# A change to a kernel

A Trainium2 kernel in raw Bass. Each change is traced through the code before it is run; then its result is given, and at the end why.

## The inputs

From the reference program:

~~~python
kernel_name = 'mk_xattn_ffn_d4_seqx_r8_6f2d93'
~~~

The reference program's inputs, by name, type and shape:

~~~text
x: float32 [1, 1024, 128]
ctx_1024: float32 [1, 6404, 128]
mask_BxSxS2_bf1: bool [1, 1024, 6404]
L0_xattn_Wq: float32 [128, 128]
L0_xattn_bq: float32 [128]
L0_xattn_Wk: float32 [128, 128]
L0_xattn_bk: float32 [128]
L0_xattn_Wv: float32 [128, 128]
L0_xattn_bv: float32 [128]
L0_xattn_Wo: float32 [128, 128]
L0_xattn_bo: float32 [128]
L0_ffn_w_gate: float32 [128, 8]
L0_ffn_c_fc: float32 [8, 128, 384]
L0_ffn_c_proj: float32 [8, 192, 128]
L1_xattn_W_q: float32 [128, 128]
L1_xattn_b_q: float32 [128]
L1_xattn_W_k: float32 [128, 128]
L1_xattn_b_k: float32 [128]
L1_xattn_W_v: float32 [128, 128]
L1_xattn_b_v: float32 [128]
L1_xattn_W_out: float32 [128, 128]
L1_xattn_b_out: float32 [128]
L1_ffn_norm_w: float32 [128]
L1_ffn_router_w: float32 [128, 8]
L1_ffn_w1: float32 [8, 128, 256]
L1_ffn_w3: float32 [8, 128, 256]
L1_ffn_w2: float32 [8, 256, 128]
L2_xattn_Wq: float32 [128, 128]
L2_xattn_Wk: float32 [128, 128]
L2_xattn_Wv: float32 [128, 128]
L2_xattn_Wo: float32 [128, 128]
L2_ffn_router_w: float32 [128, 8]
L2_ffn_router_b: float32 [8]
L2_ffn_expert_up: float32 [8, 512, 128]
L2_ffn_expert_down: float32 [8, 128, 512]
L3_xattn_W_q: float32 [128, 128]
L3_xattn_b_q: float32 [128]
L3_xattn_W_k: float32 [128, 128]
L3_xattn_b_k: float32 [128]
L3_xattn_W_v: float32 [128, 128]
L3_xattn_b_v: float32 [128]
L3_xattn_W_o: float32 [128, 128]
L3_xattn_b_o: float32 [128]
L3_ffn_Wr: float32 [8, 128]
L3_ffn_br: float32 [8]
L3_ffn_Wl1: float32 [8, 128, 512]
L3_ffn_bl1: float32 [8, 512]
L3_ffn_Wl2: float32 [8, 256, 128]
L3_ffn_bl2: float32 [8, 128]
L3_ffn_biases_N: float32 [8]
~~~

## The kernel

This version passes the check below. Parts that the changes do not touch are left out, as marked.

~~~python
import math
from collections import deque, namedtuple
from contextlib import ExitStack
import concourse.bass as bass
from concourse import mybir
ALU = mybir.AluOpType
ACT = mybir.ActivationFunctionType
AX = mybir.AxisListType
F32 = mybir.dt.float32
F16 = mybir.dt.float16
U32 = mybir.dt.uint32
U16 = mybir.dt.uint16
U8 = mybir.dt.uint8
I32 = mybir.dt.int32
P = 128
D = 128
T = 1024
NT = T // P
KEYS = 6404
HEADS, DH = 16, 8
HG = 4
NG = HEADS // HG
ROWS = P // HG
STACK = 3 * DH
QB = 512
QT = QB // P
KT = -(-KEYS // P)
CH = 512
NCH = -(-KEYS // CH)
# ... lines 30 to 37 left out
E = 8
# ... lines 39 to 41 left out
PIECES = QT * HG
RING = 6
HALF_QB = QB // 2
CTX_RING = 2
CTX_FIRST = 8
DVE_SPLITS = 4
FIRST_SPLITS = 4
W_RING = 6
W_LEN = 516
H_RING = 4
GELUS = 3
HID_RING = 2 * GELUS
ST = 2 * QB // P + E - 1
# ... lines 55 to 70 stand in the diff
PARTS = len(K_PIECES) + NDIF
FFN = [dict(fs=96, nk=2, gated=True, loops=1, alpha=1.0, beta=0.0),
       dict(fs=128, nk=2, gated=True, loops=2, alpha=1e-9, beta=1.0),
       dict(fs=128, nk=4, gated=False, loops=1, alpha=1.0, beta=0.0),
       dict(fs=128, nk=2, gated=True, loops=1, alpha=0.0, beta=1.0)]
# ... lines 76 to 79 left out
def exp_no(p, kt, half):
    return EXPS * p + 2 * kt + half
def values_of_exp(e):
    return e // EXPS, e % EXPS // 2
def piece_end(i):
    return KEYS if i == len(K_PIECES) - 1 else K_PIECES[i][1] * P
def frees(p, i):
# ... lines 87 to 94 stand in the diff
    return slice(c * CH, c * CH + chunk_of(c))
def difference(i):
# ... lines 97 to 124 stand in the diff
    return 2 if l else FIRST_SPLITS
def split_slot(l, n):
    return n % split_ring(l)
# ... lines 128 to 138 left out
def phase(p):
    return PHASES[p]
# ... lines 141 to 162 left out
def pass_before(u, lp):
    order = [x for v in range(8) for x in passes(v)]
# ... lines 165 to 170 left out
def weights_used(what, key):
    return ("down" if what == "wout" else "agc" if unit(key[0])[0] == 3 else "up"), key
def fetch_before(what, key):
    i = FETCHES.index((what, key))
    return weights_used(*FETCHES[i - W_RING]) if i >= W_RING else None
# ... lines 176 to 182 stand in the diff
def last_use(what, key):
    if what == "kv":
        return "vc" if key[2] else "kc", key[:2]
    if what == "up":
        return "agc" if FFN[unit(key[0])[0]]["gated"] else "upc", key
    return dict(score="exp", dif="relu", max="red", flipmax="finc", oT="norm", oflip="oflipc", oproj="resid", xT="xTc", logit="routea", count="slota",
# ... lines 189 to 191 left out
def in_pairs(s):
    if s.home:
        return s.home == "pair"
    what, key = s.what, s.key
    if what == "up":
        return not by_dve(*key[:2])
    return what in ("score", "dif") or what == "kv" and key[0] < 3 or what == "qproj" and key[0] in (-2, -1, 0, 1, 2, 5)
def raises(s):
    l = s.key[0] // 2 if s.what.startswith("route") else 0
# ... lines 201 to 207 stand in the diff
            "slotc": 4, "slotd": 4, "routed": 3 if l else 5 + unit(s.key[0])[1] if s.what == "routed" else 3, "bqs": 2, "mflag": 2}.get(s.what, 1)
class Order:
    def __init__(self, steps):
        self.steps = steps
        self.count, self.where, self.wslot = {}, {}, {}
        self.pair, self.before_pair = {}, {}
# ... lines 214 to 216 left out
        for s in steps:
# ... lines 218 to 242 left out
            if (s.what, s.key) in held:
                k = held.pop((s.what, s.key))
                idle.append((self.bank[k], (s.what, s.key)))
    @staticmethod
    def more(s):
        if s.what == "kload":
            return 4 * (s.key[1] == len(K_PIECES) - 1)
        return {("wffn", 1): 1, ("wffn", 2): 1, ("wffn", 3): 2}.get((s.what, s.key[0]), 0) - (s.what == "wffn")
# ... lines 251 to 256 stand in the diff
            return f"d_ctx{s.key[1] % ctx_ring(s.key[0])}"
        if s.what in ("xload", "yget"):
            return f"d_{s.what}{s.key[2]}"
        if s.what in ("win", "wout"):
# ... lines 261 to 267 left out
    def sem(self, what, *key):
        return self.where[what, key][:2] if (what, key) in self.where else (None, 0)
    def before(self, what, *key):
        name, n, k = self.where[what, key]
        return n - k
def kv_steps(l):
    out = []
    for c in range(NCH):
# ... lines 276 to 282 stand in the diff
        out += [Step("SP", "kput", (l, n)) for n in new]
    return out
def norm_steps(u, tag):
    out = []
    if tag in ("f", "a"):
        out += [Step("DVE", "sum", (u, tag)), Step("DVE", "mean", (u, tag)), Step("POOL", "center", (u, tag))]
# ... lines 289 to 299 left out
    by = "DVE" if by_dve(u, lp) or l == 3 else "ACT"
# ... lines 301 to 380 left out
    return [s._replace(home="pair") if s.what == "up" else s for s in finish_steps(7)]
HOLD = dict(
    PE=dict(score=0.216, av=0.853, up=0.89, down=0.45, kv=0.858, qproj=0.858, oproj=0.89, logit=0.79, oT=0.39, xT=0.39, gT=0.39, oflip=0.39, bias=0.6, flipmax=0.39,
            cwT=0.34, count=0.5),
    ACT=dict(exp=0.905, relu=0.905, drain=0.48, qsplit=1.33, kc=0.59, rexp=0.14, msum=1.45, gelu=0.5, tanh=0.29),
    DVE=dict(red=0.607, both=0.615, norm=0.21, rden=0.17, fina=0.26, finb=0.11, mean=0.1, routea=0.2, routeb=0.3, routee=0.56, routef=0.34, routeg=0.34,
             routeh=0.33, routej=0.2, routek=0.17, routel=0.3, routec=0.9, routed=0.5, ysum=0.85, bqs=0.27, b2s=0.1, kc=0.67, slota=0.45, slotb=0.45,
             slotc=0.6, slotd=0.6, gatea=0.36, gateb=0.36, yc=0.21, qsplit=1.23),
    POOL=dict(gatea=0.65, gateb=1.45, ksplit=1.82, fill=0.56, zcopy=0.56, var=0.16, rstd=1.0, square=1.0, scale=1.0, center=1.0, win=1.3, wout=1.3,
              scat=5.2, yget=5.2, rexp=0.3),
    SP={})
# ... lines 392 to 395 left out
def steps_before(s):
    w, key = s.what, s.key
# ... lines 398 to 422 left out
    if w == "fill":
        p, = key
# ... lines 425 to 443 stand in the diff
    if w == "wattn":
        return [(x, (2 * (key[0] - 3) + 1, NG - 1)) for x in ("qproj", "qsplit")]
    if w == "wo":
        return [("resid", (2 * (key[0] - 2) + 1,))]
    if w == "wffn":
# ... lines 449 to 455 left out
    last = FFN[l]["loops"] - 1
    if w in ("bvadd", "boadd", "oflip", "oflipc", "oproj", "resid", "zcopy", "zadd"):
        return dict(bvadd=[("norm", (end_of(u),)), ("wo", (l,))], boadd=[("wo", (l,))],
                    oflip=[("xTc", (u - 1, "a")), ("bvadd", (u,)), ("norm", (end_of(u),))], oflipc=[("oflip", key)],
                    oproj=[("oflipc", key), ("wo", (l,))], resid=[("oproj", key), ("boadd", key)], zcopy=[("scale", (u, "f"))],
                    zadd=[("ysum", (u, last, 1))])[w]
# ... lines 462 to 489 left out
    before = pass_before(u, lp)
# ... lines 491 to 524 left out
    def __init__(self, items, at=0):
        self.items, self.at = items, at
# ... lines 527 to 537 left out
class Plan:
    def __init__(self, units):
        self.before = {}
        self.units = units
        self.first, self.last = NG * units[0], NG * units[-1] + NG - 1
        phases = range(self.first, self.last + 1)
        self.after = [p + 1 for p in phases if p + 1 < 32 and softmax(phase(p + 1)[0])]
# ... lines 545 to 579 left out
        self.single, self.both, self.difs = [deque(), deque()], [deque(), deque()], deque()
# ... lines 581 to 600 left out
    def finished(self, s, t):
# ... lines 602 to 605 left out
        if k in self.holds:
            kind, i = self.holds.pop(k)
# ... lines 608 to 611 left out
    def engines(self):
        more = True
        while more:
            more = False
            for e in ("ACT", "DVE", "POOL", "SP"):
                while self.free[e] <= self.t:
# ... lines 618 to 639 left out
                    more = True
# ... lines 641 to 689 left out
        elif 2 in self.ring:
# ... lines 691 to 705 left out
    def lag(self, i):
# ... lines 707 to 712 left out
        p, kt, half = self.scores[0] if self.scores else (self.last + 1, 0, 0)
        return p * KT + kt - self.paced.get((q[0].what, q[0].key), 0)
    def ahead(self):
        if self.p is None or not self.scores:
            return 1.0
        p, kt, half = self.scores[0]
        return self.p - 1 - p + (self.issued + 2 * self.begun) / (self.singles + 2 * len(self.difs) + 2 * self.begun) - (kt + 3) / KT
    def placed_at(self, s):
        if s.what in ("up", "kv", "qproj"):
# ... lines 722 to 730 left out
    def choose(self):
# ... lines 732 to 741 left out
        if self.scores:
            p, kt, half = self.scores[0]
# ... lines 744 to 754 left out
        dif = None
        if self.p is not None and self.difs and not self.both[0] and not self.both[1]:
            d = Step("PE", "dif", (self.p, self.difs[0]))
            used = [self.done.get(x, 1e9) for x in steps_before(Step("ACT", "relu", d.key))[1:] if x in self.todo]
            if self.issued >= self.singles * self.begun // (len(self.difs) + self.begun) and max(used, default=0.0) <= self.t + 0.4 and self.can(d):
                dif = d
        if dif and (score is None or self.prefer_dif()):
            half = DIFS[dif.key[1]][1]
# ... lines 763 to 874 left out
        assert not self.scores and not self.avs and self.p is None and not any(q for x in self.heads.values() for q in x)
# ... lines 876 to 908 left out
def opening_steps():
    out = []
    def queries(u, at):
# ... lines 912 to 914 left out
        for s in finish_steps(u):
            at += gaps[s.what]
            out.append((at, s))
    queries(-2, 0)
    queries(-1, 50)
    out.extend((0 if c < 4 else 1, Step("SP", "ctx", (0, c))) for c in range(CTX_FIRST))
# ... lines 921 to 929 stand in the diff
        out += [(at + 2, Step("SP", "kput", (0, n))) for n in new]
        if c % 2 or c == NCH - 1:
# ... lines 932 to 953 stand in the diff
    def __init__(self, engine, sem):
        self.engine, self.sem, self.seen = engine, sem, {}
    def wait_ge(self, name, n):
        if n > self.seen.get(name, 0):
            self.engine.wait_ge(self.sem[name], n)
            self.seen[name] = n
class Chain:
    def __init__(self, engine, sem, n=0):
        self.engine, self.sem, self.n, self.first = engine, sem, n, n
# ... lines 963 to 969 left out
def build(nc, A, out):
    ctx = ExitStack()
    with ctx:
        def sb(name, shape, dt=F32):
            return ctx.enter_context(nc.sbuf_tensor(name, shape, dt))
        pe, act, dve, pool, sp = nc.tensor, nc.scalar, nc.vector, nc.gpsimd, nc.sync
# ... lines 976 to 985 left out
        K = [sb(n, [P, KW + NDIF * CH], F16) for n in ("KA", "KB")]
        above = sb("above", [P, 2, CH])
        V = [sb("VA", [P, KT, HEADS, VC]), sb("VB", [P, KT, HEADS, VC])]
        ctxc = sb("ctxc", [P, CTX_RING, CH])
        Qst = sb("Qst", [P, NG, T], F16)
        QP = [sb(f"QP{i}", [P, QB], F16) for i in range(3)]
# ... lines 992 to 1008 left out
        Wq = [sb(f"Wq{i}", [P, NG, P]) for i in range(2)]
        Wk = [sb(f"Wk{i}", [P, P]) for i in range(2)]
        Wv = [sb(f"Wv{i}", [P, P]) for i in range(2)]
        bqr = [sb(f"bqr{i}", [P, NG]) for i in range(2)]
        bk = [sb(f"bk{i}", [P, 1]) for i in range(2)]
# ... lines 1014 to 1020 stand in the diff
        normw = sb("normw", [P, D])
        b2 = b2d = normw[0:E, :]
# ... lines 1023 to 1043 left out
        xslot, yslot = (nc.dram_tensor(n, [SLOTS, D], F32, kind="Internal").ap() for n in ("xslot", "yslot"))
        idx = sb("idx", [P, QT, E], U32)
        r1 = sb("r1", [P, 3, QT])
        msum = sb("msum", [P, PIECES])
        mflag = sb("mflag", [P, 2])
        mcount = sb("mcount", [P, 1], I32)
# ... lines 1050 to 1065 left out
        row_u8 = slots[:].bitcast(U8)[:, 0:KEYS]
        vmean = gates[:, 2560:2560 + D]
        bigI = gates[:, 2560 + D:2560 + D + P // 2].bitcast(F16)
        gamma, beta = (cst[:, i:i + 1] for i in range(2))
        LEAST = -3.0e38
# ... lines 1071 to 1077 stand in the diff
        cleared = range(min(h.num for h in sem.values()), max(h.num for h in sem.values()) + 1)
        assert len(cleared) == len(sem)
        d_const = ctx.enter_context(nc.semaphore("d_const"))
        made = ctx.enter_context(nc.semaphore("made"))
        consts = 0
        def rows(h):
            return slice(ROWS * h, ROWS * h + ROWS)
# ... lines 1085 to 1101 left out
        def pair_of(o, what, *key):
            i = 2 * o.pair[what, key]
            return S[:, i:i + 2, :] if i < 4 else MX[:, 0:2, :]
        def bank_of(o, what, *key):
# ... lines 1106 to 1111 stand in the diff
        def values(o, l, c):
            bank, kts = bank_of(o, "kv", l, c, 1), tiles_of(c)
            for part in ([t for t in kts if keys_of(t) == P], [t for t in kts if keys_of(t) < P]):
# ... lines 1115 to 1126 left out
        def tensor(o):
# ... lines 1128 to 1138 left out
            for s in o.of("PE"):
                if s.what == "score":
                    p, kt, half = s.key
                    l, b, g = phase(p)
                    pair_free("score", p, kt, half)
                    pair = pair_of(o, "score", p, kt, half)
# ... lines 1145 to 1149 left out
                    for i, (a, e) in enumerate(K_PIECES):
                        if kt == a:
                            own.wait_ge(*o.sem("kload", p, i))
                    if kt == LAST:
                        own.wait_ge(*o.sem("krows", 1))
                    if kt == LAST:
                        pe.matmul(pair[:, 0, :], Kleft[p % 2][:], QP[p % 3][:], start=True, stop=True).then_inc(sem["score"], 1)
# ... lines 1157 to 1161 left out
                elif s.what == "av":
                    p, kt, i = s.key
                    l, b, g = phase(p)
                    cols = slice(0 if s.home == "whole" else i * HALF_QB, (i + 1) * HALF_QB)
# ... lines 1166 to 1169 left out
                    for h in range(HG):
                        if kt == LAST:
                            v, at = Vleft[l % 2][:, g * HG + h, :], prob[:, e % RING, cols]
                        else:
                            v, at = V[l % 2][:, kt, g * HG + h, :], prob[:, (e + h // 2) % RING, h % 2 * QB + cols.start:h % 2 * QB + cols.stop]
                        last = pe.matmul(AV[ROWS * h:ROWS * h + VC, cols], v, at, start=kt == 0, stop=kt == LAST)
                    last.then_inc(sem["av"], 1)
                elif s.what == "dif":
                    p, d = s.key
                    qt, half, i = DIFS[d]
                    own.wait_ge(*o.sem("krows", p))
# ... lines 1181 to 1191 stand in the diff
                    qt, c, h = ITEMS[i]
                    bank = bank_free("max", p, i)
                    own.wait_ge(*o.sem("fill", p))
                    own.wait_ge(*o.sem("kload", p, c // 2))
                    pe.matmul(bank[:, 0:chunk_of(c)], QP[p % 3][rows(h), qt * P:(qt + 1) * P], K[p % 2][rows(h), chunk(c)],
# ... lines 1197 to 1204 left out
                elif s.what == "mcount":
                    bank = bank_free("mcount")
                    own.wait_ge(*o.sem("mflag"))
                    own.wait_ge(*o.sem("rest", 0))
                    pe.matmul(bank[:, 0:1], ones[:], mflag[:, 1:2], start=True, stop=True).then_inc(sem["bgP"], 1)
# ... lines 1210 to 1228 left out
                    own.wait_ge(*o.sem("wo", l))
# ... lines 1230 to 1246 left out
                    own.wait_ge(*o.sem("wffn", l))
# ... lines 1248 to 1267 left out
                    own.wait_ge(*o.sem("xload", u, lp, i))
# ... lines 1269 to 1276 left out
                    own.wait_ge(*o.sem("win", u, lp, j))
# ... lines 1278 to 1286 left out
                    own.wait_ge(*o.sem("wout", u, lp, j))
# ... lines 1288 to 1304 left out
                    own.wait_ge(*o.sem("wattn", l))
# ... lines 1306 to 1310 left out
                    own.wait_ge(*o.sem("wattn", l))
                    own.wait_ge(*o.sem("ctx", l, c))
# ... lines 1313 to 1324 left out
        def scalar(o):
            own = Waiter(act, sem)
            for s in o.of("ACT"):
                if s.what == "exp":
                    p, kt, half = s.key
                    l = phase(p)[0]
                    e = exp_no(p, kt, half)
                    own.wait_ge(*o.sem("score", p, kt, half))
                    own.wait_ge(*o.sem("av", *values_of_exp(e - RING), 1))
                    pair = pair_of(o, "score", p, kt, half)
# ... lines 1335 to 1338 left out
                elif s.what == "relu":
                    p, d = s.key
                    own.wait_ge(*o.sem("dif", p, d))
                    if dif_before(p, d):
                        q, before = dif_before(p, d)
# ... lines 1344 to 1350 stand in the diff
                    piece = mstage[:, i % 2, 0:MASK_N]
                    act.activation(piece, piece, ACT.Copy, accum_out=msum[:, i:i + 1]).then_inc(sem["bgA"], 1)
                elif s.what == "drain":
# ... lines 1354 to 1356 left out
                    act.activation(oS[:], AV[:], ACT.Copy).then_inc(sem["bgA"], 1)
                elif s.what == "oflipc":
                    own.wait_ge(*o.sem("oflip", *s.key))
                    act.activation(xnT[:], bank_of(o, "oflip", *s.key), ACT.Copy).then_inc(sem["bgA"], 1)
                elif s.what == "xTc":
                    own.wait_ge(*o.sem("xT", *s.key))
                    act.activation(xnT[:], bank_of(o, "xT", *s.key), ACT.Copy).then_inc(sem["bgA"], 1)
                elif s.what == "rexp":
                    own.wait_ge(*o.sem("routeh", *s.key))
                    act.activation(t2[:], t1[:], ACT.Exp).then_inc(sem["bgA"], 1)
                elif s.what == "cwTc":
                    u, lp = s.key
                    own.wait_ge(*o.sem("cwT", u, lp))
                    act.activation(cwT, bank_of(o, "cwT", u, lp)[0:E, :], ACT.Copy).then_inc(sem["bgA"], 1)
                elif s.what == "gTc":
# ... lines 1372 to 1374 left out
                    act.activation(xgT[:, 4 * i * P:4 * i * P + n], bank_of(o, "gT", u, lp, i)[:, 0:n], ACT.Copy).then_inc(sem["bgA"], 1)
                elif s.what == "agc":
# ... lines 1377 to 1380 left out
                    act.activation(ag[0:fs, j % 2, :], bank_of(o, "up", u, lp, j)[0:fs, :], ACT.Copy).then_inc(sem["bgA"], 1)
                elif s.what == "tanh":
# ... lines 1383 to 1386 left out
                    act.activation(tb[0:fs, j % 2, :], ag[0:fs, j % 2, 0:2 * P], ACT.Tanh, scale=0.5).then_inc(sem["bgA"], 1)
                elif s.what == "upc":
# ... lines 1389 to 1391 left out
                    act.activation(hid[:, j % HID_RING, :], bank_of(o, "up", u, lp, j), ACT.Copy).then_inc(sem["bgA"], 1)
                elif s.what == "gelu":
# ... lines 1394 to 1396 left out
                    act.activation(h, h, ACT.Gelu).then_inc(sem["bgA"], 1)
                elif s.what == "qsplit":
# ... lines 1399 to 1402 left out
                    own.wait_ge(*o.sem("bqs", l))
                    act.activation(q16[:, g, :], bank, ACT.Identity, bias=bq[l % 2][:, 1, g:g + 1], scale=gamma)
                    act.activation(q32[:, g, :], bank, ACT.Identity, bias=bq[l % 2][:, 0, g:g + 1], scale=beta).then_inc(sem["bgA"], 1)
                elif s.what == "kc":
# ... lines 1407 to 1413 stand in the diff
                    own.wait_ge(*o.sem("kv", l, c, 1))
                    for dst, src in values(o, l, c):
                        last = act.activation(dst, src, ACT.Copy)
                    last.then_inc(sem["bgA"], 1)
        def vector(o):
            own = Waiter(dve, sem)
            full = [P, QT, E]
            for s in o.of("DVE"):
                if s.what == "red":
                    p, i = s.key
                    qt, c, h = ITEMS[i]
                    own.wait_ge(*o.sem("max", p, i))
                    own.wait_ge(*o.sem("fina", maxima_before(p)))
                    bank, part = bank_of(o, "max", p, i)[:, 0:chunk_of(c)], mpart[:, qt, h, column_of(i):column_of(i) + 1]
                    if not is_both(i):
# ... lines 1429 to 1435 stand in the diff
                    dve.tensor_reduce(mm[:], mpart[:, :, :, DIFS_IN[s.key[0]]:], AX.X, ALU.max).then_inc(sem["bgV"], 1)
                elif s.what == "finb":
                    own.wait_ge(*o.sem("fina", *s.key))
                    own.wait_ge(*o.sem("flipmax", maxima_before(s.key[0])))
                    dve.tensor_scalar(Mx[:, :, :, M_ROW], mm[:], -1.0 / M_SCALE, None, ALU.mult).then_inc(sem["bgV"], 1)
                elif s.what == "finc":
                    p, = s.key
                    own.wait_ge(*o.sem("flipmax", p))
                    dve.tensor_tensor(QP[p % 3][:], QP[p % 3][:], bank_of(o, "flipmax", p), ALU.add).then_inc(sem["red"], 1)
                elif s.what == "mflag":
                    before = o.before("mflag")
                    own.wait_ge(*o.sem("msum", PIECES - 1))
                    dve.tensor_reduce(mflag[:, 0:1], msum[:], AX.X, ALU.min).then_inc(sem["bgV"], 1)
                    dve.wait_ge(sem["bgV"], before + 1)
                    dve.tensor_scalar(mflag[:, 1:2], mflag[:, 0:1], 257.0 * MASK_N, None, ALU.is_ge).then_inc(sem["bgV"], 1)
                elif s.what == "mread":
                    own.wait_ge(*o.sem("mcount"))
                    dve.tensor_copy(mcount[:], bank_of(o, "mcount")[:, 0:1]).then_inc(sem["bgV"], 1)
# ... lines 1454 to 1505 left out
                        own.wait_ge(*o.sem("wffn", l))
# ... lines 1507 to 1560 left out
                elif s.what == "slota":
# ... lines 1562 to 1565 left out
                    more = tmp[:, 0:4 * E].rearrange("p (e i) -> p e i", i=4)
# ... lines 1567 to 1632 left out
                elif s.what == "gateb":
                    u, lp, j = s.key
                    fs = FFN[unit(u)[0]]["fs"]
                    own.wait_ge(*o.sem("gatea", u, lp, j))
                    own.wait_ge(*o.sem("down", u, lp, j - H_RING))
# ... lines 1638 to 1644 stand in the diff
                    own.wait_ge(*o.sem("kc", l, 2 * c + 1 if pair else c))
                    if pair:
                        own.wait_ge(*o.sem("ksplit", l, n - 1))
                        dve.tensor_tensor(k, k, kb32[:, 1, :], ALU.subtract).then_inc(sem["bgV"], 1)
                        before += 1
                        dve.wait_ge(sem["bgV"], before)
                    if n >= FIRST_SPLITS:
                        own.wait_ge(*o.sem("kput", l, n - FIRST_SPLITS))
                    dve.tensor_copy(hi, k).then_inc(sem["bgV"], 1)
                    dve.wait_ge(sem["bgV"], before + 1)
                    dve.tensor_tensor(lo, k, hi, ALU.subtract).then_inc(sem["bgV"], 1)
                elif s.what == "kc":
# ... lines 1657 to 1663 stand in the diff
                    own.wait_ge(*o.sem("kv", l, c, 1))
                    for dst, src in values(o, l, c):
                        last = dve.tensor_copy(dst, src)
# ... lines 1667 to 1688 left out
                elif s.what == "qsplit":
# ... lines 1690 to 1693 left out
                    own.wait_ge(*o.sem("bqs", l))
# ... lines 1695 to 1703 left out
                    own.wait_ge(*o.sem("yget", u, lp, c))
# ... lines 1705 to 1717 left out
                    own.wait_ge(*(o.sem("wattn", l) if l > 1 else o.sem("rest", 0)))
# ... lines 1719 to 1721 left out
                    own.wait_ge(*o.sem("wffn", 3))
                    dve.tensor_scalar(b2d, b2, 2.0, None, ALU.mult).then_inc(sem["bgV"], 1)
        def gpsimd(o):
            own = Waiter(pool, sem)
            full = [P, QT, D]
            for s in o.of("POOL"):
# ... lines 1728 to 1737 left out
                    own.wait_ge(*o.sem("wo", l))
# ... lines 1739 to 1744 left out
                    own.wait_ge(*o.sem("wo", l))
# ... lines 1746 to 1776 left out
                    own.wait_ge(*o.sem("wffn", 1))
# ... lines 1778 to 1793 left out
                            own.wait_ge(*o.sem("xload", *pass_before(u, lp), i))
# ... lines 1795 to 1797 left out
                elif s.what in ("win", "wout"):
# ... lines 1799 to 1805 left out
                    at = bass.IndirectOffsetOnAxis(ap=widx[:, j:j + 1], axis=0)
                    pool.indirect_dma_start(W[:, w, 0:n], None, A[f"{s.what}{unit(u)[0]}"], at).then_inc(sem[f"d_w{w}"], 16)
                elif s.what == "yget":
                    u, lp, c = s.key
                    own.wait_ge(*o.sem("slotc", u, lp))
                    own.wait_ge(*o.sem("yput", u, lp, len(FOURS) - 1))
                    for t in range(QT):
                        at = bass.IndirectOffsetOnAxis(ap=slot[:, QT * c + t:QT * c + t + 1], axis=0)
                        pool.indirect_dma_start(y12[:, QT * c + t, :], None, yslot, at).then_inc(sem[f"d_yget{c}"], 16)
# ... lines 1815 to 1821 left out
                elif s.what == "gateb":
# ... lines 1823 to 1828 left out
                    pool.wait_ge(sem["bgG"], o.before("gateb", u, lp, j) + 1)
# ... lines 1830 to 1833 left out
                elif s.what == "qadd":
                    u, g = s.key
                    own.wait_ge(*o.sem("qsplit", u, g))
# ... lines 1837 to 1843 stand in the diff
                    before = o.before("ksplit", l, n)
                    own.wait_ge(*o.sem("kc", l, 2 * c + 1 if pair else c))
                    if pair:
                        own.wait_ge(*o.sem("ksplit", l, n - 1))
                        pool.tensor_tensor(k, k, kb32[:, 1, 0:w], ALU.subtract).then_inc(sem["bgG"], 1)
# ... lines 1849 to 1855 stand in the diff
                    pool.wait_ge(sem["bgG"], before + 1)
                    pool.tensor_tensor(lo[:, 0:w], k, hi[:, 0:w], ALU.subtract).then_inc(sem["bgG"], 1)
        def wattn(l, done, queue=sp):
            for dst, src in ((bqr, "bq"), (bk, "bk"), (Wk, "Wk"), (Wv, "Wv"), (Wq, "Wq")):
                queue.dma_start(dst[l % 2][:], A[f"{src}{l}"]).then_inc(done, 16)
        def wo(l, done):
            sp.dma_start(Wo[l % 2][:], A[f"Wo{l}"]).then_inc(done, 16)
            sp.dma_start(bvo[l % 2][:], A[f"bvo{l}"].partition_broadcast(P)).then_inc(done, 16)
        def sync(o):
            own = Waiter(sp, sem)
            for s in o.of("SP"):
                if s.what == "kload":
                    p, i = s.key
# ... lines 1869 to 1876 stand in the diff
                        rows_in = slice(ROWS * h, ROWS * h + STACK)
# ... lines 1878 to 1887 stand in the diff
                    for dst, src in ((upper, A["upper"]), (ones, A["ones"])):
                        sp.dma_start(dst[:], src).then_inc(sem["d_rest"], 16)
                    for dst, src in ((iota, A["iota"]), (fours, A["fours"]), (lower, A["lower"]), (tile_no, A["tile_no"])):
                        sp.dma_start(dst[:], src.partition_broadcast(P)).then_inc(sem["d_rest"], 16)
                    sp.dma_start(row_no[:], A["row_no"]).then_inc(sem["d_rest"], 16)
                elif s.what == "mload":
                    i, = s.key
                    if i >= 2:
                        own.wait_ge(*o.sem("msum", i - 2))
                    flat = A["mask"].rearrange("(p r) k -> p (r k)", p=P)
                    sp.dma_start(mstage[:, i % 2, 0:MASK_N].bitcast(U8), flat[:, 2 * i * MASK_N:2 * (i + 1) * MASK_N]).then_inc(
                        sem[f"d_mask{i % 2}"], 16)
                elif s.what == "ctx":
                    l, c = s.key
                    own.wait_ge(*(o.sem("kv", l, c - ctx_ring(l), 1) if c >= ctx_ring(l) else o.sem("kv", l - 1, NCH - 1, 1)))
# ... lines 1903 to 1909 stand in the diff
                    own.wait_ge(*o.sem("ksplit", l, n))
                    for part, src in enumerate((hi, hi, lo)):
                        dst = kst[l % 2, :, :, DH * part:DH * part + DH, cols].rearrange("g h r k -> (g h) r k")
                        sp.dma_start(dst, src[:, 0:w]).then_inc(sem[f"d_kput{split_slot(l, n)}"], 16)
                elif s.what == "xload":
                    u, lp, i = s.key
                    own.wait_ge(*o.sem("scat", u, lp, 1))
                    own.wait_ge(*o.sem("qadd", u - 1, NG - 1))
                    if pass_before(u, lp):
                        own.wait_ge(*o.sem("yput", *pass_before(u, lp), len(FOURS) - 1))
                    four = slice(FOURS[i][0], FOURS[i][-1] + 1)
                    sp.dma_start(xg[:, four, :], xslot.rearrange("(j p) d -> p j d", p=P)[:, four, :]).then_inc(sem[f"d_xload{i}"], 16)
                elif s.what == "yput":
# ... lines 1923 to 1925 left out
                    sp.dma_start(yslot.rearrange("(j p) d -> p j d", p=P)[:, four, :], xg[:, four, :]).then_inc(sem["d_yput"], 16)
                elif s.what == "zero":
                    sp.dma_start(xslot, A["zero"]).then_inc(sem["d_zero"], 16)
                elif s.what == "wattn":
                    l, = s.key
                    own.wait_ge(*o.sem("qproj", 2 * (l - 3) + 1, NG - 1))
                    own.wait_ge(*o.sem("qsplit", 2 * (l - 3) + 1, NG - 1))
                    wattn(l, sem["d_wattn"])
                elif s.what == "wo":
                    l, = s.key
                    own.wait_ge(*o.sem("resid", 2 * (l - 2) + 1))
                    wo(l, sem["d_wo"])
# ... lines 1938 to 1941 left out
                    done = sem["d_wffn"]
# ... lines 1943 to 1952 left out
                    sp.dma_start(out.rearrange("(t p) d -> p t d", p=P)[:, tiles(b), :], xs[:, tiles(b), :]).then_inc(sem["d_out"], 16)
# ... lines 1954 to 1985 left out
                    sp.wait_ge(sem["msum"], t)
# ... lines 1987 to 1991 left out
                dve.tensor_reduce(rowany[:, t:t + 1], row_u8, AX.X, ALU.max).then_inc(sem["msum"], 1)
            dve.wait_ge(sem["msum"], NT)
# ... lines 1994 to 2067 left out
            pe.wait_ge(sem["bgA"], 1)
# ... lines 2069 to 2080 left out
            act.activation(oS[:], AV[:], ACT.Copy).then_inc(sem["bgA"], 1)
# ... lines 2082 to 2095 left out
            last.then_inc(sem["rest"], 1)
# ... lines 2097 to 2099 left out
            dve.wait_ge(sem["rest"], 1)
# ... lines 2101 to 2131 left out
        def clear_left(i):
            rows = 3 + i * (1 + HG)
# ... lines 2134 to 2176 left out
def _layout(i):
# ... lines 2178 to 2190 left out
    for l, (pre, ns) in enumerate(names):
        wq, bq, wk, bk, wv, bv, wo, bo = (np.zeros(D, f) if n == "-" else np.asarray(i[pre + n]) for n in ns.split())
# ... lines 2193 to 2248 left out
~~~

## The check

Each version is built for the chip and then run in the instruction-level simulator with its race detector on. The run must end, and the outputs must be finite and agree with the reference within bounds. A version can fail by a data race, a semaphore race, a deadlock, NaN or inf, wrong values, a read of memory that it has not written, or a refusal by the build. The simulator fills memory that was never written with NaN and refuses most reads of bytes that still belong to an earlier tile.

## Change 1, to the kernel above

~~~diff
--- before.py
+++ after.py
@@ -55,16 +55,20 @@
 SLOTS = ST * P
 FOURS = [range(i, min(i + 4, ST)) for i in range(0, ST, 4)]
 NDIF = 2
+FIRST_DIFS = 6
 KW = KEYS
 HALVES = [[(qt, c, 2 * half + j) for c in range(2 * NDIF, NCH) for qt in range(QT) for j in range(2)] for half in range(2)]
 BOTH = [[(qt, 2 * i + 1, 2 * half + j) for qt in range(QT) for i in range(NDIF) for j in range(2)] for half in range(2)]
 APART = [[(qt, c, 2 * half + j) for c in range(2 * NDIF) for qt in range(QT) for j in range(2)] for half in range(2)]
-ITEMS = HALVES[0] + HALVES[1] + BOTH[0] + BOTH[1] + APART[0] + APART[1]
+MORE = [[(qt, 2 * i + 1, 2 * half + j) for qt in range(QT) for i in range(NDIF, FIRST_DIFS) for j in range(2)] for half in range(2)]
+ITEMS = HALVES[0] + HALVES[1] + BOTH[0] + BOTH[1] + APART[0] + APART[1] + MORE[0] + MORE[1]
 FIRST_BOTH = len(HALVES[0] + HALVES[1])
 FIRST_APART = FIRST_BOTH + len(BOTH[0] + BOTH[1])
-DIFS_IN = [0 if p in (16, 23, 25) else NDIF for p in range(32)]
+FIRST_MORE = FIRST_APART + len(APART[0] + APART[1])
+DIFS_IN = [FIRST_DIFS] + [0 if p in (16, 23, 25) else NDIF for p in range(1, 32)]
 DIFS = [(qt, half, i) for qt in range(QT) for i in range(NDIF) for half in range(2)]
-SPLITS = [x for c in range(NCH) for x in [(c, False)] + [(c // 2, True)] * (c % 2 and c < 2 * NDIF)]
+DIFS += [(qt, half, i) for qt in range(QT) for i in range(NDIF, FIRST_DIFS) for half in range(2)]
+SPLITS = [[x for c in range(NCH) for x in [(c, False)] + [(c // 2, True)] * (c % 2 and c < 2 * n)] for n in (FIRST_DIFS, NDIF, NDIF, NDIF)]
 MASK_N = KEYS * T // P // 2 // PIECES
 assert MASK_N * 2 * PIECES * P == KEYS * T and 257 * MASK_N < 1 << 24
 K_PIECES = [(a, min(a + 8, LAST)) for a in range(0, LAST, 8)]
@@ -87,8 +91,8 @@
     if i == len(K_PIECES) - 1:
         return p, LAST, 0
     return p, 0 if i >= len(K_PIECES) else K_PIECES[i][1] - 1, 1
-def split_of(i):
-    return SPLITS.index((i - len(K_PIECES), True) if i >= len(K_PIECES) else (piece_end(i) // CH - (i < len(K_PIECES) - 1), False))
+def split_of(l, i):
+    return SPLITS[l].index((i - len(K_PIECES), True) if i >= len(K_PIECES) else (piece_end(i) // CH - (i < len(K_PIECES) - 1), False))
 def chunk_of(c):
     return min(CH, KEYS - c * CH)
 def chunk(c):
@@ -97,28 +101,34 @@
     return slice(KW + i * CH, KW + i * CH + CH)
 def both_of(d):
     qt, half, i = DIFS[d]
-    return [ITEMS.index((qt, 2 * i + 1, 2 * half + j)) for j in range(2)]
+    return [ITEMS.index((qt, 2 * i + 1, 2 * half + j), FIRST_BOTH if i < NDIF else FIRST_MORE) for j in range(2)]
 def is_both(i):
-    return FIRST_BOTH <= i < FIRST_APART
+    return FIRST_BOTH <= i < FIRST_APART or i >= FIRST_MORE
 def column_of(i):
     c = ITEMS[i][1]
-    return c if c >= 2 * NDIF else c // 2 + NDIF * (c % 2)
+    return c if c >= 2 * FIRST_DIFS else c // 2 + FIRST_DIFS * (c % 2)
 def difs_of(p):
-    return [d for d in range(len(DIFS)) if DIFS[d][2] < DIFS_IN[p]]
+    difs = [d for d in range(len(DIFS)) if DIFS[d][2] < DIFS_IN[p]]
+    return difs if p else sorted(difs, key=lambda d: (DIFS[d][2], DIFS[d][0], DIFS[d][1]))
 def singles_of(p, half):
     n, apart = len(HALVES[0]), FIRST_APART + half * len(APART[0])
-    return [i for i in range(apart, apart + len(APART[0])) if ITEMS[i][1] >= 2 * DIFS_IN[p]] + list(range(half * n, half * n + n))
+    alone = list(range(apart, apart + len(APART[0]))) + list(range(half * n, half * n + n))
+    return [i for i in alone if ITEMS[i][1] >= 2 * DIFS_IN[p]]
 def items_of(p):
     return singles_of(p, 0) + singles_of(p, 1) + [i for d in difs_of(p) for i in both_of(d)]
+ABOVES = 2
 def dif_before(p, d):
-    before = [x for x in difs_of(p) if x < d]
-    if before:
-        return p, before[-1]
+    order = difs_of(p)
+    at, back = order.index(d), 1 if p else ABOVES
+    if at >= back:
+        return p, order[at - back]
     left = [q for q in range(p) if softmax(phase(q)[0]) and DIFS_IN[q]]
     return (left[-1], difs_of(left[-1])[-1]) if left else None
 ITEM_DIF = {i: d for d in range(len(DIFS)) for i in both_of(d)}
-def split_behind(c):
-    return SPLITS.index((c // 2, True)) if c < 2 * NDIF else SPLITS.index((c, False))
+def split_behind(l, c):
+    return SPLITS[l].index((c // 2, True) if (c // 2, True) in SPLITS[l] else (c, False))
+def first_keys(i):
+    return difference(i) if i < NDIF else chunk(i - NDIF)
 def ctx_ring(l):
     return CTX_RING if l else CTX_FIRST
 def split_ring(l):
@@ -176,7 +186,7 @@
 Step = namedtuple("Step", "eng what key home", defaults=(None,))
 SEM_OF = dict(score="score", av="av", max="mx", flipmax="mx", oT="mx", exp="exp", red="red", finc="red", norm="red")
 GROUP = dict(PE="bgP", ACT="bgA", DVE="bgV", POOL="bgG")
-DMAS = dict(kload=4, ctx=1, win=1, wout=1, scat=4, xload=1, yput=1, yget=4, kput=3, wattn=5, wo=2, wffn=2, out=1, mload=1, krows=4, rest=14, zero=1)
+DMAS = dict(kload=4, kmore=4, ctx=1, win=1, wout=1, scat=4, xload=1, yput=1, yget=4, kput=3, wattn=5, wo=2, wffn=2, out=1, mload=1, krows=4, rest=14, zero=1)
 SIDE = ("max", "flipmax", "oT", "oflip", "oproj", "xT", "logit", "count", "cwT", "gT", "up", "down", "bias", "kv", "qproj", "mcount")
 SIDE_RING = 3
 WIDE = (16, 8), (20, 0)
@@ -201,7 +211,7 @@
     if (s.eng, s.what) == ("POOL", "gateb"):
         return 2
     if s.what == "ksplit":
-        return 3 if SPLITS[s.key[1]][1] else 2
+        return 3 if SPLITS[s.key[0]][s.key[1]][1] else 2
     if s.what == "slota":
         return 4 if s.key[0] == 0 else 3
     return {"routea": 2 if l == 3 else 1, "routef": 2, "routeg": 2, "routeh": 2, "routej": 2, "routek": 2, "routel": 2, "routec": 5, "slotb": 3,
@@ -251,6 +261,10 @@
     def dma_name(self, s):
         if s.what == "kload":
             return f"d_k{PARTS * (s.key[0] % 2) + s.key[1]}"
+        if s.what == "kmore":
+            return f"d_kmore{s.key[0]}"
+        if s.what == "krows":
+            return f"d_krows{s.key[0]}"
         if s.what == "mload":
             return f"d_mask{s.key[0] % 2}"
         if s.what == "ctx":
@@ -276,7 +290,7 @@
         out.append(Step("SP", "ctx", (l, c)))
         out.append(Step("PE", "kv", (l, c, 0)))
         out.append(Step("DVE", "kc", (l, c)) if l == 3 else Step("ACT", "kc", (l, c)))
-        new = [n for n, (i, pair) in enumerate(SPLITS) if (2 * i + 1 if pair else i) == c]
+        new = [n for n, (i, pair) in enumerate(SPLITS[l]) if (2 * i + 1 if pair else i) == c]
         out += [Step("POOL", "ksplit", (l, n)) for n in new]
         out.append(Step("PE", "kv", (l, c, 1)))
         out.append(Step("DVE", "vc", (l, c)) if l == 3 else Step("ACT", "vc", (l, c)))
@@ -425,19 +439,20 @@
         return [("score", (p - 3, LAST, 0)), ("qadd", (unit_of(p) - 2, phase(p)[2]))]
     if w == "kload":
         p, i = key
-        l, last = phase(p)[0], split_of(i)
+        l = phase(p)[0]
+        last = split_of(l, i)
         return [("score", frees(p - 2, i)), ("kput", (l, last)), ("kput", (l, max(last - 1, 0)))]
     if w in ("kv", "kc", "vc", "ksplit", "kput", "ctx"):
         l, c = key[:2]
         if w == "kv":
             return [("ctx", (l, c)), ("wattn", (l,)), ("av", (end_of_layer(l - 2), KT - 1, 1))]
         if w == "kc":
-            return [("kv", (l, c, 0)), ("ksplit", (l, split_behind(c - 2)) if c >= 2 else (l - 1, len(SPLITS) - 1))]
+            return [("kv", (l, c, 0)), ("ksplit", (l, split_behind(l, c - 2)) if c >= 2 else (l - 1, len(SPLITS[l - 1]) - 1))]
         if w == "vc":
             return [("kv", (l, c, 1))]
         if w == "ksplit":
-            i, pair = SPLITS[c]
-            return [("kc", (l, 2 * i + 1 if pair else i)), ("ksplit", (l, c - 1)), ("kput", (l, c - 2) if c >= 2 else (l - 1, len(SPLITS) - 1 - c))]
+            i, pair = SPLITS[l][c]
+            return [("kc", (l, 2 * i + 1 if pair else i)), ("ksplit", (l, c - 1)), ("kput", (l, c - 2) if c >= 2 else (l - 1, len(SPLITS[l - 1]) - 1 - c))]
         if w == "kput":
             return [("ksplit", (l, c))]
         return [("kv", (l, c - CTX_RING, 1) if c >= CTX_RING else (l - 1, NCH - 1, 1))]
@@ -921,9 +936,9 @@
     out += [(0.5, Step("SP", "krows", (0,))), (20, Step("SP", "krows", (1,))), (22, Step("SP", "rest", (0,)))]
     for c in range(NCH):
         at = 2.5 + 2.4 * c
-        new = [n for n, (i, pair) in enumerate(SPLITS) if (2 * i + 1 if pair else i) == c]
+        new = [n for n, (i, pair) in enumerate(SPLITS[0]) if (2 * i + 1 if pair else i) == c]
         out += [(at, Step("PE", "kv", (0, c, 0))), (at, Step("ACT", "kc", (0, c)))]
-        out += [(at, Step("DVE" if c < DVE_SPLITS else "POOL", "ksplit", (0, n))) for n in new]
+        out += [(at, Step("DVE" if c < DVE_SPLITS or SPLITS[0][n][1] else "POOL", "ksplit", (0, n))) for n in new]
         out += [(at + 1.1, Step("PE", "kv", (0, c, 1))), (at + 1.1, Step("ACT", "vc", (0, c)))]
         if c + CTX_FIRST < NCH:
             out.append((at + 1.1, Step("SP", "ctx", (0, c + CTX_FIRST))))
@@ -932,22 +947,23 @@
             out.append((at + 5, Step("SP", "kload", (0, c // 2))))
         if c % 2 and c < 2 * NDIF:
             out.append((at + 5, Step("SP", "kload", (0, len(K_PIECES) + c // 2))))
+        elif c % 2 and c < 2 * FIRST_DIFS:
+            out.append((at + 5, Step("SP", "kmore", (c // 2,))))
     out += [(12, Step("POOL", "fill", (0,))), (45, Step("POOL", "fill", (1,)))]
-    out += [(70 + 2 * i, Step("SP", "kload", (1, i))) for i in range(PARTS)]
     for i in range(PIECES):
-        out += [(50 + 4 * i, Step("SP", "mload", (i,))), (54 + 4 * i, Step("ACT", "msum", (i,)))]
-    single = [j for c in range(2 * NDIF, NCH) for j in sorted(range(FIRST_BOTH), key=lambda j: (ITEMS[j][0], ITEMS[j][2])) if ITEMS[j][1] == c]
-    alone, at = 4, 13.0
-    each = len(single) // (len(DIFS) - alone)
-    for d in range(len(DIFS)):
+        out += [(30 + 4 * i, Step("SP", "mload", (i,))), (34 + 4 * i, Step("ACT", "msum", (i,)))]
+    single = sorted(singles_of(0, 0) + singles_of(0, 1), key=lambda j: (ITEMS[j][0], ITEMS[j][2]))
+    at, order = 18.0, difs_of(0)
+    for n, d in enumerate(order):
+        at = max(at, 18.0 + 4.8 * DIFS[d][2])
         out += [(at, Step("PE", "dif", (0, d))), (at, Step("ACT", "relu", (0, d)))]
-        for j in ([] if d < alone else single[each * (d - alone):each * (d - alone + 1)]) + both_of(d):
+        for j in single[max(0, n - len(order) + len(single)):max(0, n - len(order) + len(single) + 1)] + both_of(d):
             out += [(at, Step("PE", "max", (0, j))), (at, Step("DVE", "red", (0, j)))]
-            at += 1.2 if d < alone else 0.62
-    assert each * (len(DIFS) - alone) == len(single)
+            at += 0.65
     out += [(at, Step("DVE", "fina", (0,))), (at, Step("DVE", "finb", (0,))), (at, Step("PE", "flipmax", (0,))), (at, Step("DVE", "finc", (0,)))]
-    out += [(100, Step("DVE", "bqs", (1,))), (100, Step("SP", "zero", (0,)))]
-    out += [(120, Step("DVE", "mflag", ())), (122, Step("PE", "mcount", ())), (124, Step("DVE", "mread", ()))]
+    out += [(at + 0.1 * i if i < 2 else 60 + 2 * i, Step("SP", "kload", (1, i))) for i in range(PARTS)]
+    out += [(90, Step("DVE", "bqs", (1,))), (90, Step("SP", "zero", (0,)))]
+    out += [(97, Step("DVE", "mflag", ())), (98, Step("PE", "mcount", ())), (99, Step("DVE", "mread", ()))]
     out.sort(key=lambda x: x[0])
     return [s for at, s in out]
 class Waiter:
@@ -1014,7 +1030,7 @@
         bq = [sb(f"bq{i}", [P, 2, NG]) for i in range(2)]
         Wo = [sb(f"Wo{i}", [P, D]) for i in range(2)]
         bvo = [sb(f"bvo{i}", [P, 2, D]) for i in range(2)]
-        kst = nc.dram_tensor("kstacks", [2, NG, HG, STACK, KEYS + NDIF * CH], F16, kind="Internal").ap()
+        kst = nc.dram_tensor("kstacks", [2, NG, HG, STACK, KEYS + FIRST_DIFS * CH], F16, kind="Internal").ap()
         W = sb("W", [P, W_RING, W_LEN])
         Wg = sb("Wg", [P, E])
         rbias = sb("rbias", [P, 2, E])
@@ -1071,7 +1087,7 @@
         names = ["score", "exp", "av", "mx", "red", "bgP", "bgA", "bgV", "bgG",
                  *(f"d_k{i}" for i in range(2 * PARTS)), "d_mask0", "d_mask1", *(f"d_ctx{i}" for i in range(CTX_FIRST)), *(f"d_w{i}" for i in range(W_RING)),
                  *(f"d_xload{i}" for i in range(len(FOURS))), "d_scat", "d_yput", "d_yget0", "d_yget1", "d_zero",
-                 *(f"d_kput{i}" for i in range(FIRST_SPLITS)), "d_krows", "d_rest", "d_wattn", "d_wo", "d_wffn", "d_out",
+                 *(f"d_kput{i}" for i in range(FIRST_SPLITS)), *(f"d_kmore{i}" for i in range(NDIF, FIRST_DIFS)), "d_krows0", "d_krows1", "d_rest", "d_wattn", "d_wo", "d_wffn", "d_out",
                  "dvs", "mtr", "msum",
                  "mload0", "mload1", "mload2", "mload3", "mconv0", "mconv1", "vec", "row", "rest"]
         sem = {n: ctx.enter_context(nc.semaphore("s_" + n)) for n in names}
@@ -1106,6 +1122,9 @@
             if (what, key) in o.pair:
                 return pair_of(o, what, *key)[:, 0, :]
             return MX[:, o.bank[what, key], :]
+        def above_of(p, d):
+            second = p == 0 and difs_of(0).index(d) % ABOVES
+            return W[:].rearrange("p a b -> p (a b)")[:, W_LEN:W_LEN + 2 * CH] if second else above[:].rearrange("p a b -> p (a b)")
         def halves(l, n):
             slot = split_slot(l, n)
             return (hi16[:, slot, :], lo16[:, slot, :]) if slot < 2 else (yb16[:, slot - 2, :], yb16[:, slot, :])
@@ -1181,11 +1200,16 @@
                     pair_free("dif", p, d)
                     pair = pair_of(o, "dif", p, d)
                     own.wait_ge(*o.sem("fill", p))
-                    own.wait_ge(*o.sem("kload", p, len(K_PIECES) + i))
+                    if i < NDIF:
+                        own.wait_ge(*o.sem("kload", p, len(K_PIECES) + i))
+                        keys = K[p % 2][:, difference(i)]
+                    else:
+                        own.wait_ge(*o.sem("krows", 1))
+                        own.wait_ge(*o.sem("kmore", i))
+                        keys = K[1][:, first_keys(i)]
                     for j in range(2):
                         h = 2 * half + j
-                        last = pe.matmul(pair[:, j, :], QP[p % 3][rows(h), qt * P:(qt + 1) * P], K[p % 2][rows(h), difference(i)],
-                                         start=True, stop=True)
+                        last = pe.matmul(pair[:, j, :], QP[p % 3][rows(h), qt * P:(qt + 1) * P], keys[rows(h), :], start=True, stop=True)
                     last.then_inc(sem["bgP"], 1)
                 elif s.what == "max":
                     p, i = s.key
@@ -1344,7 +1368,7 @@
                         for i in both_of(before):
                             own.wait_ge(*o.sem("red", q, i))
                     pair = pair_of(o, "dif", p, d)
-                    act.activation(above[:].rearrange("p a b -> p (a b)"), pair.rearrange("p a b -> p (a b)"), ACT.Relu).then_inc(sem["bgA"], 1)
+                    act.activation(above_of(p, d), pair.rearrange("p a b -> p (a b)"), ACT.Relu).then_inc(sem["bgA"], 1)
                 elif s.what == "msum":
                     i, = s.key
                     own.wait_ge(*o.sem("mload", i))
@@ -1407,7 +1431,7 @@
                     l, c = s.key
                     w = chunk_of(c)
                     own.wait_ge(*o.sem("kv", l, c, 0))
-                    own.wait_ge(*(o.sem("ksplit", l, split_behind(c - 2)) if c >= 2 else o.sem("ksplit", l - 1, len(SPLITS) - 1)))
+                    own.wait_ge(*(o.sem("ksplit", l, split_behind(l, c - 2)) if c >= 2 else o.sem("ksplit", l - 1, len(SPLITS[l - 1]) - 1)))
                     act.activation(kb32[:, c % 2, 0:w], bank_of(o, "kv", l, c, 0)[:, 0:w], ACT.Identity, bias=bk[l % 2][:]).then_inc(sem["bgA"], 1)
                 elif s.what == "vc":
                     l, c = s.key
@@ -1429,7 +1453,7 @@
                         dve.tensor_reduce(part, bank, AX.X, ALU.max).then_inc(sem["red"], 1)
                     else:
                         own.wait_ge(*o.sem("relu", p, ITEM_DIF[i]))
-                        more = above[:, h % 2, :]
+                        more = above_of(p, ITEM_DIF[i])[:, h % 2 * CH:h % 2 * CH + CH]
                         dve.tensor_tensor_reduce(more, bank, more, 1.0, LEAST, ALU.add, ALU.max, part).then_inc(sem["red"], 1)
                 elif s.what == "fina":
                     own.wait_ge(*max(o.sem("red", *s.key, i) for i in items_of(s.key[0])))
@@ -1638,7 +1662,7 @@
                     dve.tensor_tensor(hT[0:fs, j % H_RING, :], ag[0:fs, j % 2, 0:2 * P], ag[0:fs, j % 2, 2 * P:4 * P], ALU.mult).then_inc(sem["bgV"], 1)
                 elif s.what == "ksplit":
                     l, n = s.key
-                    c, pair = SPLITS[n]
+                    c, pair = SPLITS[l][n]
                     hi, lo = halves(l, n)
                     k = kb32[:, 0 if pair else c % 2, :]
                     before = o.before("ksplit", l, n)
@@ -1657,7 +1681,7 @@
                     l, c = s.key
                     w = chunk_of(c)
                     own.wait_ge(*o.sem("kv", l, c, 0))
-                    own.wait_ge(*(o.sem("ksplit", l, split_behind(c - 2)) if c >= 2 else o.sem("ksplit", l - 1, len(SPLITS) - 1)))
+                    own.wait_ge(*(o.sem("ksplit", l, split_behind(l, c - 2)) if c >= 2 else o.sem("ksplit", l - 1, len(SPLITS[l - 1]) - 1)))
                     dve.tensor_scalar(kb32[:, c % 2, 0:w], bank_of(o, "kv", l, c, 0)[:, 0:w], bk[l % 2][:], None, ALU.add).then_inc(sem["bgV"], 1)
                 elif s.what == "vc":
                     l, c = s.key
@@ -1837,7 +1861,7 @@
                     pool.tensor_tensor(Qst[:, g, block(u % 2)], q32[:, g, :], q16[:, g, :], ALU.add).then_inc(sem["bgG"], 1)
                 elif s.what == "ksplit":
                     l, n = s.key
-                    c, pair = SPLITS[n]
+                    c, pair = SPLITS[l][n]
                     hi, lo = halves(l, n)
                     w = CH if pair else chunk_of(c)
                     k = kb32[:, 0 if pair else c % 2, 0:w]
@@ -1849,7 +1873,7 @@
                         before += 1
                         pool.wait_ge(sem["bgG"], before)
                     if l:
-                        own.wait_ge(*(o.sem("kput", l, n - 2) if n >= 2 else o.sem("kput", l - 1, len(SPLITS) - 1 - n)))
+                        own.wait_ge(*(o.sem("kput", l, n - 2) if n >= 2 else o.sem("kput", l - 1, len(SPLITS[l - 1]) - 1 - n)))
                     elif n >= FIRST_SPLITS:
                         own.wait_ge(*o.sem("kput", 0, n - FIRST_SPLITS))
                     pool.tensor_copy(hi[:, 0:w], k).then_inc(sem["bgG"], 1)
@@ -1869,8 +1893,10 @@
                     l, b, g = phase(p)
                     done = sem[f"d_k{PARTS * (p % 2) + i}"]
                     cols = slice(K_PIECES[i][0] * P, piece_end(i)) if i < len(K_PIECES) else difference(i - len(K_PIECES))
-                    last = split_of(i)
+                    last = split_of(l, i)
                     own.wait_ge(*o.sem("score", *frees(p - 2, i)))
+                    if p == 1 and i < 2:
+                        own.wait_ge(*o.sem("dif", 0, difs_of(0)[-1]))
                     own.wait_ge(*o.sem("kput", l, max(last - 1, 0)))
                     own.wait_ge(*o.sem("kput", l, last))
                     for h in range(HG):
@@ -1878,10 +1904,16 @@
                         sp.dma_start(K[p % 2][rows_in, cols], kst[l % 2, g, h, :, cols]).then_inc(done, 16)
                         if i == len(K_PIECES) - 1:
                             sp.dma_start(Kleft[p % 2][rows_in, left(h)], kst[l % 2, g, h, :, KEYS - LEFT:KEYS]).then_inc(done, 16)
+                elif s.what == "kmore":
+                    i, = s.key
+                    own.wait_ge(*o.sem("kput", 0, SPLITS[0].index((i, True))))
+                    cols = slice(KEYS + i * CH, KEYS + i * CH + CH)
+                    for h in range(HG):
+                        sp.dma_start(K[1][ROWS * h:ROWS * h + STACK, first_keys(i)], kst[0, 0, h, :, cols]).then_inc(sem[f"d_kmore{i}"], 16)
                 elif s.what == "krows":
                     i, = s.key
                     for h in range(HG):
-                        sp.dma_start(K[i][ROWS * h + STACK:ROWS * h + ROWS, :], A["krows"]).then_inc(sem["d_krows"], 16)
+                        sp.dma_start(K[i][ROWS * h + STACK:ROWS * h + ROWS, :], A["krows"]).then_inc(sem[f"d_krows{i}"], 16)
                 elif s.what == "rest":
                     wattn(1, sem["d_rest"])
                     wo(0, sem["d_rest"])
@@ -1903,7 +1935,7 @@
                     sp.dma_start(context(l, c)[:, 0:chunk_of(c)], A["ctxT"][:, chunk(c)]).then_inc(sem[f"d_ctx{c % ctx_ring(l)}"], 16)
                 elif s.what == "kput":
                     l, n = s.key
-                    c, pair = SPLITS[n]
+                    c, pair = SPLITS[l][n]
                     hi, lo = halves(l, n)
                     w = CH if pair else chunk_of(c)
                     cols = slice(KEYS + c * CH, KEYS + c * CH + CH) if pair else chunk(c)
~~~

### Trace

1. The hunks, in order.
- Constants: FIRST_DIFS=6, MORE appended to ITEMS, DIFS grows to 48, DIFS_IN[0]=6, SPLITS becomes one list per layer.
- split_of and split_behind take a layer. both_of, is_both, column_of, difs_of, singles_of and dif_before are rewritten. first_keys and ABOVES are new.
- DMAS and dma_name: `kmore`, with `d_kmore2..5`; `d_krows` becomes two semaphores.
- raises, kv_steps and steps_before: SPLITS indexing.
- opening_steps: pair splits on DVE, kmore, earlier mask loads, 48 differences, kload(1,·) retimed.
- `kst` (DRAM) is widened to KEYS+6·512 columns.
- above_of: a second relu buffer inside W, elements 516 to 1539.
- PE dif, ACT relu and DVE red: new operands. SP kload(1,0..1): a wait. SP kmore: writes K[1].

2. Index tables. NCH=13, KT=51 and, taking LAST as 50, K_PIECES has 7 pieces. SPLITS[0] has 13+6=19 entries: chunk 2i is n=3i, chunk 2i+1 is 3i+1, pair i is 3i+2, and chunk 12 is n=18. Other layers have 15. Does both_of find the right copy? For i<2 the search starts at FIRST_BOTH; for i=2..5 it starts at FIRST_MORE, past the duplicates in HALVES. ITEM_DIF therefore has distinct keys.

3. Columns of mpart. Even chunks 0..10 go to columns 0..5, odd chunks 1..11 to 6..11, chunk 12 to 12. For p=0, `mpart[:, :, :, DIFS_IN[s.key[0]]:]` reads 6..12, written by the odd "both" items and chunk 12. For DIFS_IN=2 it reads 2..12: chunks 4,6,8,10 give 2..5, and 1,3,5,..11 give 6..11. For 0, chunks 0 and 2 add columns 0 and 1. Every read column is written.

4. Singles for p=0: only chunk 12, 4 qt × 4 heads = 16. The slice `single[max(0, n-48+16):max(0, n-48+17)]` is empty to n=31, is [0:1] at n=32 and [15:16] at n=47. All 16 are issued once.

5. Split buffers on two engines. Pair i on DVE subtracts into kb32[:,0]. Could Pool still be reading that slot for chunk 2i (n-2)? DVE waits ksplit(n-1), on Pool for c≥4. Pool's bgG total reaches that value only after n-2's increments as well. The next kc waits split_behind(0,c-2): kc(12) waits pair 5, and kc(11) waits pair 4, which covers reads of slot 1 too. Raises of 3 match subtract, copy, subtract, with DVE waiting on bgV between them. Closed.

6. Output slots, n%4. Split n waits kput(0,n-4) on both engines, so kput n+4 cannot issue before kput n is complete. A wait of kmore on kput 8, 11, 14 or 17 (slots 0,3,2,1) therefore cannot be met by another DMA's partial count. The Trainium skill warns of exactly that when two DMAs in flight share a semaphore.

7. Layer 1's start: split (1,0) uses slot 0, but its wait names kput(0,18), which is slot 2 and a step of the opening run, so here no wait is emitted. Slot 0's last user is n=16. SP's kload(0,5) waits kput 16 and 15; its data semaphore is awaited by PE for chunk 11 before PE reaches kv(1,0). kc(1,0) and Pool follow PE. Slot 1's last user, 17, is covered the same way: SP's kload(0,6) waits it, and PE waits for that load for chunk 12. Closed.

8. kload sources. kload(0,i) waits 3i+1 and 3i, its two chunks; piece 6 waits 18 and 17. kload(0,7) waits 2 and kload(0,8) waits 5, the pairs. kmore(i) waits 3i+2 and reads `KEYS + i * CH`; i=5 ends at KEYS+3072, the new width.

9. K[1] borrowed. kmore 2..5 write chunks 0..3, columns 0..2047, on rows 32h..32h+23. Rows 24..31 come from krows(1), which the dif awaits. Do those rows spoil a difference, since they are key rows, not difference rows? The max matmuls read the same kind of key rows with the same QP before `finc` adds the maxima, and must yield raw scores, so these QP rows should contribute nothing then; the fill lines are left out. kload(1,0) and kload(1,1) cover columns 0..2047 and wait `o.sem("dif", 0, difs_of(0)[-1])`, the last difference in issue order. The skill states that matmuls complete in program order, so all earlier reads are finished. kload(1,2..8) touch other columns.

10. krows split. Does anything now miss K[0]'s rows because score LAST names only krows 1? The first dif of p=0 waits `o.sem("krows", p)` = krows 0 earlier on PE. Keys p≥2 give (None,0), no wait.

11. Two relu buffers. Difference n uses `above` for even n and W for odd; dif_before gives n-2, whose two reds are awaited. The relus of p=1 are in the next run, which an all-engine barrier separates from the reds of p=0, so n=46, the last user of `above`, is covered. The slice `h % 2 * CH` selects the half that pair[:, j] filled, since h%2=j. Both views are fp32 SBUF, legal for ACT and DVE.

12. Who else touches W[516:1540]? Weight fetches need `widx` as an offset; its computation is left out, but the weights follow routing of unit 0, which follows attention after fina, which awaits every red of p=0. Other startup aliases of W lie in left-out lines. The context ring at layer 0 needs eight buffers, more than ctxc's two, and `context` is not printed; W has six slots, as does hid (HID_RING=6, bank-wide). No printed line places context in W.

13. Deadlock: is the opening order topological? dif group i starts no earlier than 18+4.8i. Pair 2 at 14.5 on DVE, kput 16.5, kmore(2) 19.5, first use after 27.6. Group time is 8·1.3=10.4, so i=2 really starts at 38.8; kmore(5) at 33.9 precedes i=5. Chunk 12 is loaded at 36.3 and first used at 59.6. End: 18+62.4+10.4=90.8, where kload(1,0) is placed after the last dif. mload(i) at 30+4i follows msum(i-2) at 26+4i. msum(15) at 94 precedes mflag at 97. No backward edge.

14. Earlier mask loads. mload(0) and mload(1) carry no buffer wait, and move from 50 and 54 to 30 and 34, before kload(0,6). If mstage lies over context or split buffers, that is newly exposed; its definition is left out, so nothing is shown against it.

15. Semaphores rise by five names, contiguous as the assert needs. MASK_N=1601 is unchanged; SBUF does not grow.

16. Weighing. The printed lines close ordering, counts, columns and cycles. The riskiest new access is the relu into W, ordered by the n-2 reds and, against fetches, by fina. What remains possible is an unseen alias of W or mstage, which would appear as a data race. The forecast is a pass.

Verdict before the run: it passes the check (chance of passing: 70 in 100).

### Result

The version passed the check. It also gave the right result on a Trainium2 chip.

## Why change 1 passed

A near version failed with a semaphore race:

~~~text
SemaphoreRace: SP (I-196) increments semaphore 160:s_d_krows from 64 to 80 and is not ordered after PE (I-468)'s wait for it >= 64, which can be met by SP (I-105) (incremented it to 16), SP (I-106) (incremented it to 32), SP (I-107) (incremented it to 48), SP (I-108) (incremented it to 64) and also by SP (I-106) (incremented it to 32), SP (I-107) (incremented it to 48), SP (I-108) (incremented it to 64) and this update: on hardware the wait may pass after either.
~~~

From that version to this one:

~~~diff
--- before.py
+++ after.py
@@ -264,4 +264,6 @@
         if s.what == "kmore":
             return f"d_kmore{s.key[0]}"
+        if s.what == "krows":
+            return f"d_krows{s.key[0]}"
         if s.what == "mload":
             return f"d_mask{s.key[0] % 2}"
@@ -1086,5 +1088,5 @@
                  *(f"d_k{i}" for i in range(2 * PARTS)), "d_mask0", "d_mask1", *(f"d_ctx{i}" for i in range(CTX_FIRST)), *(f"d_w{i}" for i in range(W_RING)),
                  *(f"d_xload{i}" for i in range(len(FOURS))), "d_scat", "d_yput", "d_yget0", "d_yget1", "d_zero",
-                 *(f"d_kput{i}" for i in range(FIRST_SPLITS)), *(f"d_kmore{i}" for i in range(NDIF, FIRST_DIFS)), "d_krows", "d_rest", "d_wattn", "d_wo", "d_wffn", "d_out",
+                 *(f"d_kput{i}" for i in range(FIRST_SPLITS)), *(f"d_kmore{i}" for i in range(NDIF, FIRST_DIFS)), "d_krows0", "d_krows1", "d_rest", "d_wattn", "d_wo", "d_wffn", "d_out",
                  "dvs", "mtr", "msum",
                  "mload0", "mload1", "mload2", "mload3", "mconv0", "mconv1", "vec", "row", "rest"]
@@ -1912,5 +1914,5 @@
                     i, = s.key
                     for h in range(HG):
-                        sp.dma_start(K[i][ROWS * h + STACK:ROWS * h + ROWS, :], A["krows"]).then_inc(sem["d_krows"], 16)
+                        sp.dma_start(K[i][ROWS * h + STACK:ROWS * h + ROWS, :], A["krows"]).then_inc(sem[f"d_krows{i}"], 16)
                 elif s.what == "rest":
                     wattn(1, sem["d_rest"])
~~~

The riskiest place is the first difference's `own.wait_ge(*o.sem("krows", p))`. `krows` (0) and (1) each issue four DMAs adding 16, so on one `d_krows` they are counts 16 to 64 and 80 to 128. The near version's message says PE's wait for >= 64 can be met by SP I-106 to I-108 plus I-196, without I-105: one head's rows of `K[0]` could still be missing. The passing lines name `d_krows0` and `d_krows1`, so the first count reaches 64 only when all four of its own DMAs have added. The rule is the message's; the Trainium skill's DMA page says the same of two DMAs in flight sharing a semaphore.

The older kernel shared `d_krows` too. There the first difference stood at 13.0; likely `kput` for chunk 5 at 16.5, which waits on its split, thus on `kc` and on PE's `kv` at 14.5, held SP behind PE's wait before `krows` (1) at 20. Now the difference stands at 18.0, chunk 6's `kv` is at 16.9 and its `kput` at 18.9, and chunk 7's `kput` comes at 21.3, so nothing orders the two. How the near version behaves on a chip is not shown.

The trace in hindsight. Step 10 came nearest: it tested whether a reader of `K[0]` lost a wait through the split, and found none, but did not ask what a shared `d_krows` would allow once the first difference moved from 13.0 to 18.0. Step 6 applied the shared-semaphore rule to `kput` only. Step 16 named the relu into W as the riskiest access; the near run shows the `krows` count was a live one. Steps 9, 12 and 14 rested on left-out lines (the fill, `context`, `mstage`). The passing run on simulator and chip shows no fault from these in that run; it does not show the lines.

To carry over. When a change moves a wait later in its engine's order, check that further DMAs on the same semaphore are still ordered after that wait or after the increments it counts, or give each batch its own semaphore.
